# A change to a kernel

A Trainium2 kernel in raw Bass. Each change is traced through the code before it is run; then its result is given, and at the end why.

## The inputs

From the reference program:

~~~python
kernel_name = 'mk_adj_resnorm_d4_adj_r2_b1f5b5'
~~~

The reference program's inputs, by name, type and shape:

~~~text
x: float32 [128, 128, 128]
adj: float32 [128, 128, 128]
nodemask: float32 [128, 128]
L0_gnn_W: float32 [128, 128]
L0_gnn_bias: float32 [128]
L0_gnn_prelu_a: float32 []
L1_gnn_weight: float32 [128, 128]
L1_gnn_bias: float32 [128]
L2_gnn_weight: float32 [5, 128, 128]
L2_gnn_w_ih: float32 [384, 128]
L2_gnn_w_hh: float32 [384, 128]
L2_gnn_b_ih: float32 [384]
L2_gnn_b_hh: float32 [384]
L3_gnn_W1: float32 [5, 128, 256]
L3_gnn_b1: float32 [5, 256]
L3_gnn_W2: float32 [5, 256, 128]
L3_gnn_b2: float32 [5, 128]
L3_gnn_fusion_w: float32 [5]
~~~

## The kernel

This version passes the check below. Parts that the changes do not touch are left out, as marked.

~~~python
from contextlib import ExitStack
import concourse.bass as bass
from concourse import mybir
ALU = mybir.AluOpType
ACT = mybir.ActivationFunctionType
F32 = mybir.dt.float32
F32R = mybir.dt.float32r
F16 = mybir.dt.float16
AX_X = mybir.AxisListType.X
P = 128
EPS = 1e-5
RUNS = [[(0, 25)], [(0, 9)], [(0, 1), (9, 6)], [(6, 3), (12, 3)], [(3, 3), (9, 3)]]
SIZES = [sum(n for _, n in runs) for runs in RUNS]
OFFS = [sum(SIZES[:g]) for g in range(len(SIZES))]
SLOTS = sum(SIZES)
NODES = SIZES[0]
NG = len(RUNS)
SQ = [n * n for n in SIZES]
SQ_OFFS = [sum(SQ[:g]) for g in range(NG)]
def graph_stack_kernel(nc, x, adj, nodemask, w0, bias0, prelu_a, w1, bias1, gw, w_ih, w_hh,
                       b_ih, b_hh, l3_w1, l3_b1, l3_w2, l3_b2, fusion_w, out):
    B, N, D = x.shape
    L = gw.shape[0]
    G4 = 4
    STEPS_A = B // G4
    ITERS = B // (2 * G4)
    GC = 16
    STEPS_C = B // GC
    PAIRS = GC // 2
    ON_POOL = 8
    ON_ACT = GC - ON_POOL
    GATE = 3 * D
    HC = l3_w1.shape[2] // P
    CS = GC * SLOTS
    SMALL = 6 + NG + NG * HC
    assert N == P and D == P
    an_dram = nc.dram_tensor("an_dram", (B, sum(SQ)), F32, kind="Internal").ap()
    adj_nm = adj.rearrange("s n m -> n s m")
    x_nm = x.rearrange("s n d -> n s d")
    out_nm = out.rearrange("s n d -> n s d")
    ctx = ExitStack()
    with ctx:
        def sem(name):
            return ctx.enter_context(nc.semaphore(name))
        def sb(name, shape, dt=F32, scope=ctx):
            return scope.enter_context(nc.sbuf_tensor(name, shape, dt))
        x2 = sb("x2", [P, B * D])
# ... lines 48 to 56 left out
        nbn = sb("nbn", [P, 1])
# ... lines 58 to 70 left out
        psum = ctx.enter_context(nc.psum_tensor("psum", [P, 8 * 512], F32))
        bank = [psum[:, i * 512:(i + 1) * 512] for i in range(8)]
# ... lines 73 to 86 left out
        ADJ = [sb(f"adj{i}", [P, G4 * N], scope=sa) for i in range(4)]
        X0 = [sb(f"x0_{i}", [P, G4 * D], scope=sa) for i in range(4)]
        ADJT = [sb(f"adjT{i}", [P, G4 * N], scope=sa) for i in range(4)]
# ... lines 90 to 92 left out
        U = sb("u", [P, G4 * D], scope=sa)
        V = sb("v", [P, G4 * D], scope=sa)
# ... lines 95 to 101 left out
        VE0, VE1 = (sb(f"ve{i}", [P, G4], scope=sa) for i in range(2))
        RS0 = [sb(f"rs0_{i}", [P, G4], scope=sa) for i in range(2)]
        RS1 = [sb(f"rs1_{i}", [P, G4], scope=sa) for i in range(2)]
        sa.close()
        m2 = sb("m2", [P, B // 2 * 2 * SLOTS])
        n2 = sb("n2", [P, B // 2 * 2 * SLOTS])
        sbb = ExitStack()
        ADJR = [sb(f"adjr{s}", [P, G4 * N], scope=sbb) for s in range(2)]
        A16 = [sb(f"a16_{s}", [P, G4 * N], F16, scope=sbb) for s in range(2)]
        X2S = [sb(f"x2s{s}", [P, G4 * D], scope=sbb) for s in range(2)]
        HT = [sb(f"ht{s}", [P, G4 * N], scope=sbb) for s in range(2)]
        HT_HI = [sb(f"hth{s}", [P, G4 * N], F32R, scope=sbb) for s in range(2)]
        HT_LO = [sb(f"htl{s}", [P, G4 * N], F32R, scope=sbb) for s in range(2)]
        PT_HI = [sb(f"pth{s}", [P, G4 * N], F32R, scope=sbb) for s in range(2)]
        PT_LO = [sb(f"ptl{s}", [P, G4 * N], F32R, scope=sbb) for s in range(2)]
        HN_HI = [sb(f"hnh{s}", [P, G4 * D], F16, scope=sbb) for s in range(2)]
        HN_LO = [sb(f"hnl{s}", [P, G4 * D], F16, scope=sbb) for s in range(2)]
        RT = [sb(f"rt{s}", [P, G4 * N], scope=sbb) for s in range(2)]
        ZW = [sb(f"zw{s}", [P, G4 * N], scope=sbb) for s in range(2)]
        ZH = [sb(f"zh{s}", [P, G4 * N], scope=sbb) for s in range(2)]
        YB = [sb(f"yb{s}", [P, G4 * D], scope=sbb) for s in range(2)]
        STB = [sb(f"stb{s}", [P, G4 * 6], scope=sbb) for s in range(2)]
        MVB = [sb(f"mvb{s}", [P, G4 * 2], scope=sbb) for s in range(2)]
        VEB = [sb(f"veb{s}", [P, G4], scope=sbb) for s in range(2)]
        RSB = [sb(f"rsb{s}", [P, G4], scope=sbb) for s in range(2)]
        sbb.close()
        X3S = sb("x3s", [P, PAIRS * D])
        SP_T = sb("sp_t", [P, CS])
        HID = [sb(f"hid{c}", [P, CS]) for c in range(HC)]
        TT = sb("tt", [P, CS])
        TN = sb("tn", [P, PAIRS * P])
        OT = sb("ot", [P, CS])
        YO = sb("yo", [P, 2 * GC * D])
        STC = sb("stc", [P, GC * 6])
        MVC = sb("mvc", [P, 2 * GC * 2])
        VEC = sb("vec", [P, GC])
        RSC = sb("rsc", [P, 2 * GC])
        NMC = sb("nmc", [P, 2 * GC])
# ... lines 140 to 155 left out
        l3_ld = sem("l3_ld")
# ... lines 157 to 167 left out
        def sem2(name):
            return [sem(f"{name}{s}") for s in range(2)]
        b_ldx, b_lda, b_a16 = sem2("b_ldx"), sem2("b_lda"), sem2("b_a16")
        b_t0, b_h0 = sem2("b_t0"), sem2("b_h0")
        b_hnh, b_hnl, b_hth, b_htl = sem2("b_hnh"), sem2("b_hnl"), sem2("b_hth"), sem2("b_htl")
        b_at, b_ph, b_pl = sem2("b_at"), sem2("b_ph"), sem2("b_pl")
        b_R, b_I, b_Z = sem2("b_R"), sem2("b_I"), sem2("b_Z")
        b_r, b_t1, b_t2, b_z, b_n = sem2("b_r"), sem2("b_t1"), sem2("b_t2"), sem2("b_z"), sem2("b_n")
        b_zh, b_hn, b_q, b_h, b_tp = sem2("b_zh"), sem2("b_hn"), sem2("b_q"), sem2("b_h"), sem2("b_tp")
        b_ye, b_ym = sem2("b_ye"), sem2("b_ym")
        b_y, b_bs, b_mv, b_ve, b_rs, b_x3 = (sem2("b_y"), sem2("b_bs"), sem2("b_mv"), sem2("b_ve"),
                                             sem2("b_rs"), sem2("b_x3"))
        c_ldx, c_s, c_st = sem("c_ldx"), sem("c_s"), sem("c_st")
        c_h = [sem(f"c_h{c}") for c in range(HC)]
        c_rh = [sem(f"c_rh{c}") for c in range(HC)]
        c_t, c_tt, c_tts, c_n, c_tn = sem("c_t"), sem("c_tt"), sem("c_tts"), sem("c_n"), sem("c_tn")
        c_nm = sem("c_nm")
        c_yoh = sem("c_yoh")
        c_dev = sem("c_dev")
# ... lines 187 to 191 left out
        def steps_a(role):
            last_lag = 4
            total = STEPS_A + last_lag
            def peeled(k):
                role(k, k % 4, lambda lag: 0 <= k - lag < STEPS_A)
            return peeled, total
        def run_a(eng, role):
            peeled, total = steps_a(role)
            for k in range(4):
                peeled(k)
            with eng.Fori(1, STEPS_A // 4) as j:
                for m in range(4):
                    role(j * 4 + m, m, lambda lag: True)
            for k in range(STEPS_A, total):
                peeled(k)
        items = [(s, l) for l in range(L) for s in range(2)]
        W = G4 * N // 2
        lo_half, hi_half = slice(0, W), slice(W, 2 * W)
        def run_b(eng, half_step):
            n = len(items)
            def item(i, it):
                at = it + i // n
                if isinstance(at, int) and not 0 <= at < ITERS:
                    return None
                return (*items[i % n], at)
            def half(j, it):
                tails = [t if t and t[1] == L - 1 else None for t in (item(j - d, it) for d in (1, 3, 5))]
                half_step(item(j, it), item(j - 1, it), item(j + 1, it), tails)
            def body(it):
                for j in range(n):
                    half(j, it)
            half(-1, 0)
            body(0)
            with eng.Fori(1, ITERS - 1) as it:
                body(it)
            body(ITERS - 1)
            for j in range(5):
                half(n + j, ITERS - 1)
        def run_c(eng, step):
            for k in range(4):
                step(k, k % 2, lambda lag: k - lag >= 0)
            with eng.Fori(2, STEPS_C // 2) as j:
                for m in range(2):
                    step(j * 2 + m, m, lambda lag: True)
            for k in range(STEPS_C, STEPS_C + 3):
                step(k, k % 2, lambda lag: k - lag < STEPS_C)
        def wait_apart(eng, signal, value):
            eng.wait_ge(w_ident, 2)
            eng.wait_ge(signal, value)
        def slots(t, g):
            return t.rearrange("p (s c) -> p s c", c=SLOTS)[:, :, OFFS[g]:OFFS[g] + SIZES[g]]
        def slots2(lo, g):
            two = psum[:, lo * 512:(lo + 2) * 512].rearrange("p (b x) -> p b x", b=2)[:, :, 0:GC // 2 * SLOTS]
            return two.rearrange("p b (s c) -> p b s c", c=SLOTS)[:, :, :, OFFS[g]:OFFS[g] + SIZES[g]]
        def by_group(lo, g):
            c = GC * (OFFS[g] - NODES) if g else 0
            return bank[lo + (g > 0)][:, c:c + GC * SIZES[g]]
        def grp(t, g):
            return t[:, GC * OFFS[g]:GC * (OFFS[g] + SIZES[g])]
        def per_graph(ap, g):
            return ap.rearrange("p (s n) -> p s n", n=SIZES[g])
        def cols(t, i):
            return t[:, i * P:(i + 1) * P]
        def bc4(t):
            return t[:, :].unsqueeze(1).to_broadcast([P, G4, D])
        def v4(t):
            return t.rearrange("p (s d) -> p s d", s=G4)
        @block.sync
        def _(sp):
# ... lines 261 to 276 left out
            def load_a(k, m, has):
                if not has(0):
                    return
                if not (isinstance(k, int) and k < 4):
                    sp.wait_ge(a_w0, k - 3)
                sp.dma_start(v4(ADJ[m][:, :]), adj_nm[:, bass.ds(k * G4, G4), :]).then_inc(a_ld[m], 16)
                sp.dma_start(v4(X0[m][:, :]), x_nm[:, bass.ds(k * G4, G4), :]).then_inc(a_ld[m], 16)
            for k in range(4):
                load_a(k, k, lambda lag: True)
            sp.dma_start(adj25[:, :].rearrange("s (i j) -> s i j", i=NODES),
                         adj[:, 0:NODES, 0:NODES]).then_inc(w_ld_a25, 16)
            sp.dma_start(fw[:, :], fusion_w.partition_broadcast(P)).then_inc(w_ld_fw, 16)
            sp.dma_start(v1[:, :].rearrange("p (g e) -> p g e", g=NG),
# ... lines 290 to 295 left out
            def load_b(s, it):
                if not (isinstance(it, int) and it == 0):
                    sp.wait_ge(b_t0[s], it)
                    sp.wait_ge(b_hnl[s], L * it - (L - 1))
                    sp.wait_ge(b_a16[s], it)
                q = it * 2 + s
                sp.dma_start(X2S[s][:, :], x2[:, bass.ds(q * G4 * D, G4 * D)]).then_inc(b_ldx[s], 16)
                sp.dma_start(v4(ADJR[s][:, :]), adj_nm[:, bass.ds(q * G4, G4), :]).then_inc(b_lda[s], 16)
            sp.wait_ge(w_v, W_AN)
            sp.dma_start(an_dram, anT[:, :]).then_inc(an_st, 16)
# ... lines 306 to 314 left out
            for g in range(NG):
                at = 0
                for m0, cnt in RUNS[g]:
                    for par in range(2):
                        r, c = par * NODES + m0, par * SLOTS + OFFS[g]
                        sp.dma_start(m2v[r:r + cnt, :, c:c + SIZES[g]], an[g][at:at + cnt, par:B:2, :])\
                          .then_inc(l3_ld, 16)
                    at += cnt
                for par in range(2):
                    r = par * SLOTS + OFFS[g]
                    sp.dma_start(n2v[r:r + SIZES[g], :, r:r + SIZES[g]], an[g][:, par:B:2, :])\
                      .then_inc(l3_ld, 16)
            with sp.Fori(1, ITERS) as it:
                for s in range(2):
                    load_b(s, it)
            def step_c(k, m, has):
                if has(0):
                    if isinstance(k, int) and k == 0:
                        for s in range(2):
                            sp.wait_ge(b_x3[s], ITERS * G4)
                    else:
                        sp.wait_ge(c_s, k)
                    xv = x2[0:NODES, bass.ds(k * GC * D, GC * D)].rearrange("p (i t d) -> p i t d", t=2, d=D)
                    for par in range(2):
                        sp.dma_start(X3S[par * NODES:(par + 1) * NODES, :].rearrange("p (i d) -> p i d", d=D),
                                     xv[:, :, par, :]).then_inc(c_ldx, 16)
                if has(3):
                    sp.wait_ge(c_yoh, 2 * (k - 2))
                    sp.wait_ge(c_yop, k - 2)
                    h = (m + 1) % 2
                    sp.dma_start(out_nm[:, bass.ds((k - 3) * GC, GC), :],
                                 YO[:, h * GC * D:(h + 1) * GC * D].rearrange("p (s d) -> p s d", s=GC))\
                      .then_inc(c_out[h], 16)
            run_c(sp, step_c)
            for i in range(2):
                sp.wait_ge(c_out[i], 16 * (STEPS_C // 2))
        @block.gpsimd
        def _(pool):
            nc.gpsimd.memset(ident[:, :], 0.0).then_inc(w_ident, 1)
            pool.wait_ge(w_ident, 1)
# ... lines 355 to 362 left out
            def rstd(mv, ve, rs, n, s_mv, at, s_ve, s_rs):
                pool.wait_ge(s_mv, at)
                nc.gpsimd.tensor_tensor(ve[:, :], mv.rearrange("p (s t) -> p s t", t=2)[:, :, 1],
                                        eps[:, 0:n], ALU.add).then_inc(s_ve, 1)
                pool.wait_ge(s_ve, at)
                nc.gpsimd.tensor_tensor(rs, ve[:, :], half[:, 0:n], ALU.pow).then_inc(s_rs, 1)
            def step_a(k, m, has):
# ... lines 370 to 373 left out
                if has(2):
                    pool.wait_ge(a_x1, k - 1)
                    nc.gpsimd.tensor_tensor(v4(X1B[m % 2][:, :]), v4(X1[(m - 2) % 4][:, :]),
                                            bc4(bias1_bc), ALU.add).then_inc(a_x1b, 1)
                if has(3):
                    rstd(MV1[(m - 3) % 2][:, :], VE1, RS1[(m - 3) % 2][:, :], G4, a_mv1, k - 2, a_ve1, a_rs1)
# ... lines 380 to 384 left out
            for h in range(2):
                w = B // 2 * SLOTS
                nc.gpsimd.memset(n2[:, h * w:(h + 1) * w], 0.0).then_inc(n2_zero, 1)
                nc.gpsimd.memset(m2[:, h * w:(h + 1) * w], 0.0).then_inc(n2_zero, 1)
            def half_b(cur, prev, nxt, tails):
                if prev:
                    s, l, it = prev
                    n1 = it * L + l + 1
                    pool.wait_ge(b_z[s], n1)
                    nc.gpsimd.tensor_tensor(ZH[s][:, :], ZW[s][:, :], HT[s][:, :], ALU.mult)\
                      .then_inc(b_zh[s], 1)
                if nxt:
                    s, l, it = nxt
                    n1 = it * L + l + 1
                    pool.wait_ge(b_hth[s], n1)
                    if l == 0:
                        pool.wait_ge(b_h0[s], it + 1)
                    nc.gpsimd.tensor_tensor(HT_LO[s][:, :], HT[s][:, :], HT_HI[s][:, :].bitcast(F32),
                                            ALU.subtract).then_inc(b_htl[s], 1)
                if tails[0]:
                    s, l, it = tails[0]
                    q = it * 2 + s
                    wait_apart(pool, b_ye[s], it + 1)
                    nc.gpsimd.tensor_tensor(v4(YB[s][:, :]), v4(YB[s][:, :]),
                                            maskT[:, bass.ds(q * G4, G4)].unsqueeze(2).to_broadcast([P, G4, D]),
                                            ALU.mult).then_inc(b_ym[s], 1)
                    wait_apart(pool, b_ym[s], it + 1)
                    nc.gpsimd.tensor_tensor(YB[s][:, :], YB[s][:, :], x2[:, bass.ds(q * G4 * D, G4 * D)],
                                            ALU.add).then_inc(b_y[s], 1)
                if tails[1]:
                    s, l, it = tails[1]
                    rstd(MVB[s][:, :], VEB[s], RSB[s][:, :], G4, b_mv[s], it + 1, b_ve[s], b_rs[s])
            run_b(pool, half_b)
            def step_c(k, m, has):
                if has(3):
                    wait_apart(pool, c_rs, k - 2)
                    if has(5):
                        wait_apart(pool, c_out[(m + 1) % 2], (k - 3 - (m + 1) % 2) * 8)
                    c0, c1 = (m + 1) % 2 * GC + ON_ACT, (m + 1) % 2 * GC + GC
                    yo = YO[:, c0 * D:c1 * D].rearrange("p (s d) -> p s d", d=D)
                    nc.gpsimd.tensor_tensor(
                        yo, x2[:, bass.ds(((k - 3) * GC + ON_ACT) * D, ON_POOL * D)].rearrange("p (s d) -> p s d", d=D),
                        MVC[:, 2 * c0:2 * c1:2].unsqueeze(2).to_broadcast([P, ON_POOL, D]),
                        ALU.subtract).then_inc(c_dev, 1)
                    pool.wait_ge(c_dev, k - 2)
                    nc.gpsimd.tensor_tensor(yo, yo, RSC[:, c0:c1].unsqueeze(2).to_broadcast([P, ON_POOL, D]),
                                            ALU.mult).then_inc(c_yop, 1)
                if has(2) and has(4):
                    wait_apart(pool, c_yop, k - 3)
                    pool.wait_ge(c_yoh, 2 * (k - 3))
                if has(2):
                    rstd(MVC[:, m * GC * 2:(m + 1) * GC * 2], VEC, RSC[:, m * GC:(m + 1) * GC], GC,
                         c_mv, k - 1, c_ve, c_rs)
            run_c(pool, step_c)
        @block.scalar
        def _(act):
# ... lines 441 to 474 left out
            def split_x(s, it):
                act.wait_ge(b_ldx[s], 16 * it + 16)
                if not (isinstance(it, int) and it == 0):
                    act.wait_ge(b_at[s], it * L)
                nc.scalar.activation(HN_HI[s][:, :], X2S[s][:, :], ACT.Copy).then_inc(b_hnh[s], 1)
            def half_b(cur, prev, nxt, tails):
                if cur:
                    s, l, it = cur
                    act.wait_ge(b_at[s], it * L + l + 1)
                    nc.scalar.activation(PT_HI[s][:, :], bank[4 * s + 3][:, :], ACT.Copy)\
                      .then_inc(b_ph[s], 1)
                if prev:
                    s, l, it = prev
                    act.wait_ge(b_t2[s], 2 * (it * L + l + 1))
                    nc.scalar.activation(RT[s][:, hi_half], RT[s][:, hi_half], ACT.Tanh, bias=nbn[:, 0:1], scale=-1.0)\
                      .then_inc(b_n[s], 1)
                if nxt and nxt[1] == 0:
                    split_x(nxt[0], nxt[2])
                if cur:
                    s, l, it = cur
                    act.wait_ge(b_R[s], it * L + l + 1)
                    for part in (lo_half, hi_half):
                        nc.scalar.activation(RT[s][:, part], bank[4 * s + 0][:, part], ACT.Sigmoid,
                                             bias=brz[:, 0:1]).then_inc(b_r[s], 1)
                if nxt:
                    s, l, it = nxt
                    if l == 0:
                        act.wait_ge(b_t0[s], it + 1)
                        nc.scalar.activation(HT_HI[s][:, :], bank[4 * s + 2][:, :], ACT.Copy)\
                          .then_inc(b_hth[s], 1)
                    else:
                        act.wait_ge(b_h[s], 2 * (it * L + l))
                        nc.scalar.activation(HT_HI[s][:, :], HT[s][:, :], ACT.Copy).then_inc(b_hth[s], 1)
                if tails[0]:
                    s, l, it = tails[0]
                    act.wait_ge(b_tp[s], it * L + L)
                    nc.scalar.activation(YB[s][:, :], bank[4 * s + 0][:, :], ACT.Copy).then_inc(b_ye[s], 1)
                elif nxt and nxt[1] > 0:
                    s, l, it = nxt
                    act.wait_ge(b_tp[s], it * L + l)
                    nc.scalar.activation(HN_HI[s][:, :], bank[4 * s + 0][:, :], ACT.Copy)\
                      .then_inc(b_hnh[s], 1)
                if cur:
                    s, l, it = cur
                    n1 = it * L + l + 1
                    act.wait_ge(b_t2[s], 2 * n1 - 1)
                    nc.scalar.activation(RT[s][:, lo_half], RT[s][:, lo_half], ACT.Tanh, bias=nbn[:, 0:1], scale=-1.0)\
                      .then_inc(b_n[s], 1)
                    act.wait_ge(b_Z[s], n1)
                    nc.scalar.activation(ZW[s][:, :], bank[4 * s + 1][:, :], ACT.Sigmoid,
                                         bias=brz[:, 1:2]).then_inc(b_z[s], 1)
            act.wait_ge(w_v, W_BRZ)
            act.wait_ge(a_x2, STEPS_A)
            run_b(act, half_b)
            def apply_c(k, m, some):
                h = (m + 1) % 2
                for i in some:
                    c = h * GC + i
                    last = nc.scalar.activation(YO[:, c * D:(c + 1) * D],
                                                x2[:, bass.ds(((k - 3) * GC + i) * D, D)],
                                                ACT.Identity, bias=NMC[:, c:c + 1], scale=RSC[:, c:c + 1])
                last.then_inc(c_yoh, 1)
            def step_c(k, m, has):
                if has(1):
                    act.wait_ge(c_n, k)
                    nc.scalar.activation(TN[0:2 * SLOTS, :], psum[0:2 * SLOTS, 6 * 512:8 * 512], ACT.Copy)\
                      .then_inc(c_tn, 1)
                if has(0):
                    act.wait_ge(c_s, k + 1)
                    nc.scalar.activation(SP_T[:, :].rearrange("p (b x) -> p b x", b=2),
                                         psum[:, 0:2 * 512].rearrange("p (b x) -> p b x", b=2)[:, :, 0:CS // 2],
                                         ACT.Copy).then_inc(c_st, 1)
                if has(1):
                    act.wait_ge(c_o, k)
                    for g in range(NG):
                        nc.scalar.activation(slots(OT[:, :], g).rearrange("p (b s) c -> p b s c", b=2),
                                             slots2(6, g), ACT.Relu,
                                             bias=nwb2[:, g:g + 1], scale=nw[:, g:g + 1]).then_inc(c_ro, 1)
                if has(3):
                    wait_apart(act, c_nm, k - 2)
                    if has(5):
                        wait_apart(act, c_out[(m + 1) % 2], (k - 3 - (m + 1) % 2) * 8)
                    apply_c(k, m, range(ON_ACT // 2))
                if has(0):
                    act.wait_ge(c_h[0], k + 1)
                    for g in range(NG):
                        nc.scalar.activation(grp(HID[0], g), by_group(2, g), ACT.Relu,
                                             bias=b1T[:, g * HC:g * HC + 1]).then_inc(c_rh[0], 1)
                    act.wait_ge(c_t, k + 1)
                    nc.scalar.activation(slots(TT[:, :], 0), per_graph(by_group(0, 0), 0), ACT.Copy)\
                      .then_inc(c_tt, 1)
                if has(3):
                    apply_c(k, m, range(ON_ACT // 2, ON_ACT))
            for s in range(2):
                act.wait_ge(b_x3[s], ITERS * G4)
            run_c(act, step_c)
        @block.vector
        def _(dve):
            def norm(tile, st, mv, n, s_in, at, s_bs, s_mv):
                wait_apart(dve, s_in, at)
                for i in range(n):
                    last = nc.vector.bn_stats(st[:, 6 * i:6 * i + 6], tile[:, i * D:(i + 1) * D])
                last.then_inc(s_bs, 1)
                wait_apart(dve, s_bs, at)
                for i in range(n):
                    last = nc.vector.bn_aggr(mv[:, 2 * i:2 * i + 2], st[:, 6 * i:6 * i + 6])
                last.then_inc(s_mv, 1)
            def apply(dst, tile, mv, rs, n, s_rs, at, s_out):
                dve.wait_ge(s_rs, at)
                for i in range(n):
                    last = nc.vector.tensor_scalar(dst(i), tile[:, i * D:(i + 1) * D], mv[:, 2 * i:2 * i + 1],
                                                   rs[:, i:i + 1], ALU.subtract, ALU.mult)
                last.then_inc(s_out, 1)
# ... lines 588 to 596 left out
            def link(ins):
                count[0] += 1
                ins.then_inc(w_v, 1)
                dve.wait_ge(w_v, count[0])
# ... lines 601 to 681 left out
            def apply_some(tail, first_graph):
                s, l, it = tail
                wait_apart(dve, b_rs[s], it + 1)
                for i in range(first_graph, first_graph + G4 // 2):
                    nc.vector.tensor_scalar(x2[:, bass.ds(((it * 2 + s) * G4 + i) * D, D)], cols(YB[s], i),
                                            MVB[s][:, 2 * i:2 * i + 1], RSB[s][:, i:i + 1],
                                            ALU.subtract, ALU.mult).then_inc(b_x3[s], 1)
            def split_x(s, it):
                dve.wait_ge(b_lda[s], 16 * it + 16)
                nc.vector.tensor_scalar(A16[s][:, :], ADJR[s][:, :], 0.0, None, ALU.not_equal)\
                  .then_inc(b_a16[s], 1)
                dve.wait_ge(b_hnh[s], it * L + 1)
                nc.vector.tensor_tensor(HN_LO[s][:, :], X2S[s][:, :], HN_HI[s][:, :], ALU.subtract)\
                  .then_inc(b_hnl[s], 1)
            def gate_n(s, part, at):
                dve.wait_ge(b_r[s], at)
                nc.vector.scalar_tensor_tensor(RT[s][:, part], bank[4 * s + 2][:, part], bhh[:, 2:3],
                                               RT[s][:, part], ALU.add, ALU.mult).then_inc(b_t1[s], 1)
                dve.wait_ge(b_t1[s], at)
                nc.vector.tensor_tensor(RT[s][:, part], bank[4 * s + 3][:, part], RT[s][:, part], ALU.add)\
                  .then_inc(b_t2[s], 1)
            def blend(s, part, at):
                dve.wait_ge(b_n[s], at)
                nc.vector.scalar_tensor_tensor(RT[s][:, part], ZW[s][:, part], 1.0, RT[s][:, part],
                                               ALU.subtract, ALU.mult).then_inc(b_q[s], 1)
            def half_b(cur, prev, nxt, tails):
                if nxt and not cur:
                    split_x(nxt[0], nxt[2])
                if cur:
                    s, l, it = cur
                    n1 = it * L + l + 1
                    if l == 0:
                        dve.wait_ge(b_hth[s], n1)
                        if not (isinstance(it, int) and it == 0):
                            dve.wait_ge(b_tp[s], it * L)
                        nc.vector.tensor_copy(HT[s][:, :], bank[4 * s + 2][:, :]).then_inc(b_h0[s], 1)
                    else:
                        dve.wait_ge(b_hnh[s], n1)
                        nc.vector.tensor_tensor(HN_LO[s][:, :], bank[4 * s + 0][:, :], HN_HI[s][:, :],
                                                ALU.subtract).then_inc(b_hnl[s], 1)
                if prev:
                    s, l, it = prev
                    n1 = it * L + l + 1
                    gate_n(s, hi_half, 2 * n1)
                    dve.wait_ge(b_z[s], n1)
                    blend(s, lo_half, 2 * n1 - 1)
                if tails[2]:
                    apply_some(tails[2], 0)
                if cur:
                    s, l, it = cur
                    n1 = it * L + l + 1
                    dve.wait_ge(b_ph[s], n1)
                    nc.vector.tensor_tensor(PT_LO[s][:, :], bank[4 * s + 3][:, :],
                                            PT_HI[s][:, :].bitcast(F32), ALU.subtract).then_inc(b_pl[s], 1)
                if prev:
                    s, l, it = prev
                    n1 = it * L + l + 1
                    blend(s, hi_half, 2 * n1)
                    dve.wait_ge(b_zh[s], n1)
                    for part, at in ((lo_half, 2 * n1 - 1), (hi_half, 2 * n1)):
                        dve.wait_ge(b_q[s], at)
                        nc.vector.tensor_tensor(HT[s][:, part], RT[s][:, part], ZH[s][:, part], ALU.add)\
                          .then_inc(b_h[s], 1)
                if nxt and cur and nxt[1] == 0:
                    split_x(nxt[0], nxt[2])
                if tails[1]:
                    s, l, it = tails[1]
                    wait_apart(dve, b_y[s], it + 1)
                    for i in range(G4):
                        last = nc.vector.bn_stats(STB[s][:, 6 * i:6 * i + 6], cols(YB[s], i))
                    last.then_inc(b_bs[s], 1)
                if cur:
                    s, l, it = cur
                    n1 = it * L + l + 1
                    dve.wait_ge(b_hn[s], n1)
                    dve.wait_ge(b_I[s], n1)
                    gate_n(s, lo_half, 2 * n1 - 1)
                if tails[1]:
                    s, l, it = tails[1]
                    wait_apart(dve, b_bs[s], it + 1)
                    for i in range(G4):
                        last = nc.vector.bn_aggr(MVB[s][:, 2 * i:2 * i + 2], STB[s][:, 6 * i:6 * i + 6])
                    last.then_inc(b_mv[s], 1)
                if tails[2]:
                    apply_some(tails[2], G4 // 2)
            run_b(dve, half_b)
            def step_c(k, m, has):
                if has(2):
                    dve.wait_ge(c_f, k - 1)
                    if has(4):
                        dve.wait_ge(c_yop, k - 3)
                    for h in range(2):
                        w = GC // 2 * D
                        xs = x2[0:NODES, bass.ds(((k - 2) * 2 + h) * w, w)]
                        nc.vector.tensor_tensor(xs, psum[0:NODES, 2 * 512 + h * w:2 * 512 + (h + 1) * w], xs, ALU.add)\
                          .then_inc(c_x, 1)
                    wait_apart(dve, c_x, 2 * (k - 1))
                    for i in range(GC):
                        last = nc.vector.bn_stats(STC[:, 6 * i:6 * i + 6],
                                                  x2[:, bass.ds(((k - 2) * GC + i) * D, D)])
                    last.then_inc(c_bs, 1)
                    wait_apart(dve, c_bs, k - 1)
                    for i in range(GC):
                        last = nc.vector.bn_aggr(MVC[:, (m * GC + i) * 2:(m * GC + i) * 2 + 2],
                                                 STC[:, 6 * i:6 * i + 6])
                    last.then_inc(c_mv, 1)
                if has(1):
                    ov = OT[:, :].rearrange("p (s c) -> p s c", c=SLOTS)
                    dve.wait_ge(c_ro, NG * k)
                    done = 0
                    for g in range(1, NG):
                        at = OFFS[g]
                        for n0, cnt in RUNS[g]:
                            if done:
                                dve.wait_ge(c_add, (k - 1) * ADDS + done)
                            nc.vector.tensor_tensor(ov[:, :, n0:n0 + cnt], ov[:, :, n0:n0 + cnt],
                                                    ov[:, :, at:at + cnt], ALU.add).then_inc(c_add, 1)
                            at += cnt
                            done += 1
                if has(0):
                    dve.wait_ge(c_h[1], k + 1)
                    for g in range(NG):
                        nc.vector.tensor_scalar(grp(HID[1], g), by_group(4, g),
                                                b1T[:, g * HC + 1:g * HC + 2], 0.0, ALU.add, ALU.max)\
                          .then_inc(c_rh[1], 1)
                    dve.wait_ge(c_t, k + 1)
                    for g in range(1, NG):
                        last = nc.vector.tensor_copy(slots(TT[:, :], g), per_graph(by_group(0, g), g))
                    last.then_inc(c_tts, 1)
                if has(2):
                    dve.wait_ge(c_rs, k - 1)
                    nc.vector.scalar_tensor_tensor(NMC[:, m * GC:(m + 1) * GC],
                                                   MVC[:, m * GC * 2:(m + 1) * GC * 2:2], -1.0,
                                                   RSC[:, m * GC:(m + 1) * GC], ALU.mult, ALU.mult)\
                      .then_inc(c_nm, 1)
            run_c(dve, step_c)
        @block.tensor
        def _(pe):
# ... lines 820 to 837 left out
            def four(dst, lhs, rhs, signal):
                for i in range(G4):
                    last = mm(cols(dst, i), lhs(i), rhs(i), start=True, stop=True)
                last.then_inc(signal, 1)
# ... lines 842 to 861 left out
                    four(bank[2], lambda i: cols(YT0, i), lambda i: w0_sb[:, :], a_z0)
                if has(2):
                    pe.wait_ge(a_x1, k - 1)
                    mp = (m - 2) % 4
                    four(bank[3], lambda i: cols(X1[mp], i), lambda i: cols(ADJT[mp], i), a_y1)
            run_a(pe, step_a)
            def hi_passes(dst, w_h, w_l, col, h, start):
                mm(dst[:, :], w_h[:, col:col + P], h[:, :], start=start, stop=False)
                mm(dst[:, :], w_l[:, col:col + P], h[:, :], start=False, stop=False)
            def lo_pass(dst, w_h, col, lo, stop):
                return mm(dst[:, :], w_h[:, col:col + P], lo[:, :], start=False, stop=stop)
            def start(s, it):
                pe.wait_ge(b_ldx[s], 16 * it + 16)
                if not (isinstance(it, int) and it == 0):
                    pe.wait_ge(b_t1[s], 2 * L * it)
                for i in range(G4):
                    last = nc.tensor.transpose(cols(bank[4 * s + 2], i), cols(X2S[s], i), ident[:, :])
                last.then_inc(b_t0[s], 1)
            def half_b(cur, prev, nxt, tails):
                if nxt and not cur:
                    start(nxt[0], nxt[2])
                if cur:
                    s, l, it = cur
                    n1 = it * L + l + 1
                    g = l * GATE
                    b_r0, b_z1, b_n2, b_m3 = bank[4 * s:4 * s + 4]
                    if l == 0:
                        pe.wait_ge(b_a16[s], it + 1)
                    pe.wait_ge(b_hnh[s], n1)
                    if not (l == 0 and isinstance(it, int) and it == 0):
                        pe.wait_ge(b_t2[s], 2 * (it * L + l))
                    for i in range(G4):
                        mm(cols(b_m3, i), cols(HN_HI[s], i), cols(A16[s], i), start=i == 0, stop=False,
                           skip_group_check=True)
                    pe.wait_ge(b_hth[s], n1)
                    if l == 0:
                        pe.wait_ge(b_h0[s], it + 1)
                    hi_passes(b_n2, wh_hi, wh_lo, 2 * P, HT_HI[s], True)
                    pe.wait_ge(b_hnl[s], n1)
                    for i in range(G4):
                        last = mm(cols(b_m3, i), cols(HN_LO[s], i), cols(A16[s], i), start=False, stop=i == G4 - 1,
                                  skip_group_check=True)
                    last.then_inc(b_at[s], 1)
                    hi_passes(b_z1, wh_hi, wh_lo, P, HT_HI[s], True)
                    if l == 0 and not (isinstance(it, int) and it == 0):
                        pe.wait_ge(b_ye[s], it)
                    hi_passes(b_r0, wh_hi, wh_lo, 0, HT_HI[s], True)
                    pe.wait_ge(b_htl[s], n1)
                    lo_pass(b_r0, wh_hi, 0, HT_LO[s], False)
                    pe.wait_ge(b_ph[s], n1)
                    hi_passes(b_r0, wx_hi, wx_lo, g, PT_HI[s], False)
                    pe.wait_ge(b_pl[s], n1)
                    lo_pass(b_r0, wx_hi, g, PT_LO[s], True).then_inc(b_R[s], 1)
                    hi_passes(b_m3, wx_hi, wx_lo, g + 2 * P, PT_HI[s], True)
                    lo_pass(b_m3, wx_hi, g + 2 * P, PT_LO[s], True).then_inc(b_I[s], 1)
                    lo_pass(b_n2, wh_hi, 2 * P, HT_LO[s], True).then_inc(b_hn[s], 1)
                if nxt and cur and nxt[1] == 0:
                    start(nxt[0], nxt[2])
                if prev:
                    s, l, it = prev
                    n1 = it * L + l + 1
                    pe.wait_ge(b_r[s], 2 * n1)
                    for i in range(G4):
                        if i % 2 == 0:
                            pe.wait_ge(b_h[s], 2 * n1 - 1 + i // 2)
                        last = nc.tensor.transpose(cols(bank[4 * s], i), cols(HT[s], i), ident[:, :])
                    last.then_inc(b_tp[s], 1)
                if cur:
                    s, l, it = cur
                    hi_passes(b_z1, wx_hi, wx_lo, g + P, PT_HI[s], False)
                    lo_pass(b_z1, wh_hi, P, HT_LO[s], False)
                    lo_pass(b_z1, wx_hi, g + P, PT_LO[s], True).then_inc(b_Z[s], 1)
            pe.wait_ge(a_x2, STEPS_A)
            run_b(pe, half_b)
            W2 = 2 * SLOTS
            def step_c(k, m, has):
                if has(2):
                    pe.wait_ge(c_add, (k - 1) * ADDS)
                    for i in range(GC):
                        last = nc.tensor.transpose(psum[0:NODES, 2 * 512 + i * P:2 * 512 + (i + 1) * P],
                                                   OT[:, i * SLOTS:i * SLOTS + NODES], ident[:, :])
                    last.then_inc(c_f, 1)
                if has(1):
                    pe.wait_ge(c_tt, k)
                    pe.wait_ge(c_tts, k)
                    for i in range(PAIRS):
                        last = nc.tensor.transpose(psum[0:W2, 6 * 512 + i * P:6 * 512 + (i + 1) * P],
                                                   TT[:, i * W2:(i + 1) * W2], ident[:, :])
                    last.then_inc(c_n, 1)
                if has(0):
                    pe.wait_ge(c_ldx, 32 * k + 32)
                    for i in range(PAIRS):
                        c = i % (PAIRS // 2) * W2
                        last = mm(bank[i // (PAIRS // 2)][:, c:c + W2], X3S[0:2 * NODES, i * D:(i + 1) * D],
                                  m2[0:2 * NODES, bass.ds((k * PAIRS + i) * W2, W2)], start=True, stop=True)
                    last.then_inc(c_s, 1)
                if has(1):
                    pe.wait_ge(c_tn, k)
                    for i in range(PAIRS):
                        c = i % (PAIRS // 2) * W2
                        last = mm(bank[6 + i // (PAIRS // 2)][:, c:c + W2], TN[0:W2, i * P:(i + 1) * P],
                                  n2[0:W2, bass.ds(((k - 1) * PAIRS + i) * W2, W2)], start=True, stop=True)
                    last.then_inc(c_o, 1)
                if has(0):
                    pe.wait_ge(c_st, k + 1)
                    if has(2):
                        pe.wait_ge(c_x, 2 * (k - 1))
                    for c in range(HC):
                        for g in range(NG):
                            last = mm(by_group(2 + 2 * c, g), v1[:, (g * HC + c) * P:(g * HC + c + 1) * P],
                                      slots(SP_T[:, :], g), start=True, stop=True)
                        last.then_inc(c_h[c], 1)
                    for g in range(NG):
                        for c in range(HC):
                            pe.wait_ge(c_rh[c], NG * k + g + 1)
                            last = mm(by_group(0, g), v2[:, (g * HC + c) * P:(g * HC + c + 1) * P],
                                      grp(HID[c], g), start=c == 0, stop=c == HC - 1)
                    last.then_inc(c_t, 1)
            pe.wait_ge(l3_ld, 16 * L3_LOADS)
            for s in range(2):
                pe.wait_ge(b_x3[s], ITERS * G4)
            run_c(pe, step_c)
W_BRZ, W_FMX, W_DEG, W_AN, W_ALL = 2, 4, 9, 13, 16
ADDS = sum(len(r) for r in RUNS[1:])
L3_LOADS = 2 * sum(len(r) for r in RUNS) + 2 * NG
_INS = ['x', 'adj', 'nodemask', 'L0_gnn_W', 'L0_gnn_bias', 'L0_gnn_prelu_a', 'L1_gnn_weight', 'L1_gnn_bias',
        'L2_gnn_weight', 'L2_gnn_w_ih', 'L2_gnn_w_hh', 'L2_gnn_b_ih', 'L2_gnn_b_hh', 'L3_gnn_W1', 'L3_gnn_b1',
        'L3_gnn_W2', 'L3_gnn_b2', 'L3_gnn_fusion_w']
def kernel(**inputs):
# ... lines 991 to 996 left out
    for name in _INS:
# ... lines 998 to 1001 left out
        args.append(nc.dram_tensor(f"in_{name}_dram", a.shape, _mybir.dt.from_np(a.dtype), kind="ExternalInput").ap())
    shape = tuple(inputs['x'].shape)
    args.append(nc.dram_tensor("out_0_dram", shape, _mybir.dt.float32, kind="ExternalOutput").ap())
# ... lines 1005 to 1008 left out
~~~

## The check

Each version is built for the chip and then run in the instruction-level simulator with its race detector on. The run must end, and the outputs must be finite and agree with the reference within bounds. A version can fail by a data race, a semaphore race, a deadlock, NaN or inf, wrong values, a read of memory that it has not written, or a refusal by the build. The simulator fills memory that was never written with NaN and refuses most reads of bytes that still belong to an earlier tile. The race detector takes semaphore waits and drains, with what follows from them, as order. Queue order serves between TensorE's matmuls and transposes, except in the row-tile case below; on another engine it does not order a compute instruction's write after an earlier compute instruction's read, whatever the distance. It also counts as data races, when nothing orders them, two engines on one PSUM bank and 32-partition quadrant, reads included; two matmuls from different row tiles of one tiling mode into one bank and quadrant; and two Pool instructions in which different Q7 cores both read or both write the same 16 partitions, the cores being counted from each operand's start partition. A wait on an engine's compute instruction covers its earlier compute instructions. Most reads of SBUF or PSUM bytes last written under another tensor's name are refused, padding included.

## Change 1, to the kernel above

~~~diff
--- before.py
+++ after.py
@@ -105,10 +105,19 @@
         sa.close()
         m2 = sb("m2", [P, B // 2 * 2 * SLOTS])
         n2 = sb("n2", [P, B // 2 * 2 * SLOTS])
+        x2s_pair = sb("x2s", [P, 2 * G4 * D])
+        adjr_pair = sb("adjr", [P, 2 * G4 * N])
+        X2S = [x2s_pair[:, s * G4 * D:(s + 1) * G4 * D] for s in range(2)]
+        ADJR = [adjr_pair[:, s * G4 * N:(s + 1) * G4 * N] for s in range(2)]
+        X3S = [x2s_pair[:, :], adjr_pair[:, :]]
+        assert PAIRS * D == 2 * G4 * D and N == D
+        YB = [sb(f"yb{s}", [P, G4 * D]) for s in range(2)]
+        STB = [sb(f"stb{s}", [P, G4 * 6]) for s in range(2)]
+        MVB = [sb(f"mvb{s}", [P, G4 * 2]) for s in range(2)]
+        VEB = [sb(f"veb{s}", [P, G4]) for s in range(2)]
+        RSB = [sb(f"rsb{s}", [P, G4]) for s in range(2)]
         sbb = ExitStack()
-        ADJR = [sb(f"adjr{s}", [P, G4 * N], scope=sbb) for s in range(2)]
         A16 = [sb(f"a16_{s}", [P, G4 * N], F16, scope=sbb) for s in range(2)]
-        X2S = [sb(f"x2s{s}", [P, G4 * D], scope=sbb) for s in range(2)]
         HT = [sb(f"ht{s}", [P, G4 * N], scope=sbb) for s in range(2)]
         HT_HI = [sb(f"hth{s}", [P, G4 * N], F32R, scope=sbb) for s in range(2)]
         HT_LO = [sb(f"htl{s}", [P, G4 * N], F32R, scope=sbb) for s in range(2)]
@@ -119,13 +128,7 @@
         RT = [sb(f"rt{s}", [P, G4 * N], scope=sbb) for s in range(2)]
         ZW = [sb(f"zw{s}", [P, G4 * N], scope=sbb) for s in range(2)]
         ZH = [sb(f"zh{s}", [P, G4 * N], scope=sbb) for s in range(2)]
-        YB = [sb(f"yb{s}", [P, G4 * D], scope=sbb) for s in range(2)]
-        STB = [sb(f"stb{s}", [P, G4 * 6], scope=sbb) for s in range(2)]
-        MVB = [sb(f"mvb{s}", [P, G4 * 2], scope=sbb) for s in range(2)]
-        VEB = [sb(f"veb{s}", [P, G4], scope=sbb) for s in range(2)]
-        RSB = [sb(f"rsb{s}", [P, G4], scope=sbb) for s in range(2)]
         sbb.close()
-        X3S = sb("x3s", [P, PAIRS * D])
         SP_T = sb("sp_t", [P, CS])
         HID = [sb(f"hid{c}", [P, CS]) for c in range(HC)]
         TT = sb("tt", [P, CS])
@@ -177,7 +180,8 @@
         b_ye, b_ym = sem2("b_ye"), sem2("b_ym")
         b_y, b_bs, b_mv, b_ve, b_rs, b_x3 = (sem2("b_y"), sem2("b_bs"), sem2("b_mv"), sem2("b_ve"),
                                              sem2("b_rs"), sem2("b_x3"))
-        c_ldx, c_s, c_st = sem("c_ldx"), sem("c_s"), sem("c_st")
+        c_ldx = [sem(f"c_ldx{i}") for i in range(2)]
+        c_s, c_st = sem("c_s"), sem("c_st")
         c_h = [sem(f"c_h{c}") for c in range(HC)]
         c_rh = [sem(f"c_rh{c}") for c in range(HC)]
         c_t, c_tt, c_tts, c_n, c_tn = sem("c_t"), sem("c_tt"), sem("c_tts"), sem("c_n"), sem("c_tn")
@@ -327,25 +331,31 @@
             with sp.Fori(1, ITERS) as it:
                 for s in range(2):
                     load_b(s, it)
-            def step_c(k, m, has):
-                if has(0):
-                    if isinstance(k, int) and k == 0:
-                        for s in range(2):
-                            sp.wait_ge(b_x3[s], ITERS * G4)
-                    else:
-                        sp.wait_ge(c_s, k)
-                    xv = x2[0:NODES, bass.ds(k * GC * D, GC * D)].rearrange("p (i t d) -> p i t d", t=2, d=D)
-                    for par in range(2):
-                        sp.dma_start(X3S[par * NODES:(par + 1) * NODES, :].rearrange("p (i d) -> p i d", d=D),
-                                     xv[:, :, par, :]).then_inc(c_ldx, 16)
-                if has(3):
+            def load_c(k):
+                for s in range(2):
+                    sp.wait_ge(b_x3[s], (k + 1) * G4 * GC // (2 * G4))
+                xv = x2[0:NODES, k * GC * D:(k + 1) * GC * D].rearrange("p (i t d) -> p i t d", t=2, d=D)
+                for par in range(2):
+                    sp.dma_start(X3S[k % 2][par * NODES:(par + 1) * NODES, :].rearrange("p (i d) -> p i d", d=D),
+                                 xv[:, :, par, :]).then_inc(c_ldx[k % 2], 16)
+            for s in range(2):
+                sp.wait_ge(b_t0[s], ITERS)
+                sp.wait_ge(b_hnl[s], L * (ITERS - 1) + 1)
+            load_c(0)
+            for s in range(2):
+                sp.wait_ge(b_a16[s], ITERS)
+            load_c(1)
+            for k in range(STEPS_C + 3):
+                if k + 2 < STEPS_C:
+                    sp.wait_ge(c_s, k + 1)
+                    load_c(k + 2)
+                if k >= 3:
                     sp.wait_ge(c_yoh, 2 * (k - 2))
                     sp.wait_ge(c_yop, k - 2)
-                    h = (m + 1) % 2
-                    sp.dma_start(out_nm[:, bass.ds((k - 3) * GC, GC), :],
+                    h = (k + 1) % 2
+                    sp.dma_start(out_nm[:, (k - 3) * GC:(k - 2) * GC, :],
                                  YO[:, h * GC * D:(h + 1) * GC * D].rearrange("p (s d) -> p s d", s=GC))\
                       .then_inc(c_out[h], 16)
-            run_c(sp, step_c)
             for i in range(2):
                 sp.wait_ge(c_out[i], 16 * (STEPS_C // 2))
         @block.gpsimd
@@ -486,7 +496,7 @@
                 if prev:
                     s, l, it = prev
                     act.wait_ge(b_t2[s], 2 * (it * L + l + 1))
-                    nc.scalar.activation(RT[s][:, hi_half], RT[s][:, hi_half], ACT.Tanh, bias=nbn[:, 0:1], scale=-1.0)\
+                    nc.scalar.activation(bank[4 * s + 2][:, hi_half], RT[s][:, hi_half], ACT.Tanh, bias=nbn[:, 0:1], scale=-1.0)\
                       .then_inc(b_n[s], 1)
                 if nxt and nxt[1] == 0:
                     split_x(nxt[0], nxt[2])
@@ -518,7 +528,7 @@
                     s, l, it = cur
                     n1 = it * L + l + 1
                     act.wait_ge(b_t2[s], 2 * n1 - 1)
-                    nc.scalar.activation(RT[s][:, lo_half], RT[s][:, lo_half], ACT.Tanh, bias=nbn[:, 0:1], scale=-1.0)\
+                    nc.scalar.activation(bank[4 * s + 2][:, lo_half], RT[s][:, lo_half], ACT.Tanh, bias=nbn[:, 0:1], scale=-1.0)\
                       .then_inc(b_n[s], 1)
                     act.wait_ge(b_Z[s], n1)
                     nc.scalar.activation(ZW[s][:, :], bank[4 * s + 1][:, :], ACT.Sigmoid,
@@ -566,7 +576,7 @@
                 if has(3):
                     apply_c(k, m, range(ON_ACT // 2, ON_ACT))
             for s in range(2):
-                act.wait_ge(b_x3[s], ITERS * G4)
+                act.wait_ge(b_tp[s], ITERS * L)
             run_c(act, step_c)
         @block.vector
         def _(dve):
@@ -702,7 +712,8 @@
                   .then_inc(b_t2[s], 1)
             def blend(s, part, at):
                 dve.wait_ge(b_n[s], at)
-                nc.vector.scalar_tensor_tensor(RT[s][:, part], ZW[s][:, part], 1.0, RT[s][:, part],
+                n = bank[4 * s + 2][:, part]
+                nc.vector.scalar_tensor_tensor(n, ZW[s][:, part], 1.0, n,
                                                ALU.subtract, ALU.mult).then_inc(b_q[s], 1)
             def half_b(cur, prev, nxt, tails):
                 if nxt and not cur:
@@ -740,7 +751,7 @@
                     dve.wait_ge(b_zh[s], n1)
                     for part, at in ((lo_half, 2 * n1 - 1), (hi_half, 2 * n1)):
                         dve.wait_ge(b_q[s], at)
-                        nc.vector.tensor_tensor(HT[s][:, part], RT[s][:, part], ZH[s][:, part], ALU.add)\
+                        nc.vector.tensor_tensor(HT[s][:, part], bank[4 * s + 2][:, part], ZH[s][:, part], ALU.add)\
                           .then_inc(b_h[s], 1)
                 if nxt and cur and nxt[1] == 0:
                     split_x(nxt[0], nxt[2])
@@ -865,6 +876,14 @@
                     mp = (m - 2) % 4
                     four(bank[3], lambda i: cols(X1[mp], i), lambda i: cols(ADJT[mp], i), a_y1)
             run_a(pe, step_a)
+            W2 = 2 * SLOTS
+            def support(k, m):
+                pe.wait_ge(c_ldx[m], 16 * (k - m) + 32)
+                for i in range(PAIRS):
+                    c = i % (PAIRS // 2) * W2
+                    last = mm(bank[i // (PAIRS // 2)][:, c:c + W2], X3S[m][0:2 * NODES, i * D:(i + 1) * D],
+                              m2[0:2 * NODES, bass.ds((k * PAIRS + i) * W2, W2)], start=True, stop=True)
+                last.then_inc(c_s, 1)
             def hi_passes(dst, w_h, w_l, col, h, start):
                 mm(dst[:, :], w_h[:, col:col + P], h[:, :], start=start, stop=False)
                 mm(dst[:, :], w_l[:, col:col + P], h[:, :], start=False, stop=False)
@@ -873,7 +892,7 @@
             def start(s, it):
                 pe.wait_ge(b_ldx[s], 16 * it + 16)
                 if not (isinstance(it, int) and it == 0):
-                    pe.wait_ge(b_t1[s], 2 * L * it)
+                    pe.wait_ge(b_h[s], 2 * L * it)
                 for i in range(G4):
                     last = nc.tensor.transpose(cols(bank[4 * s + 2], i), cols(X2S[s], i), ident[:, :])
                 last.then_inc(b_t0[s], 1)
@@ -915,17 +934,22 @@
                     hi_passes(b_m3, wx_hi, wx_lo, g + 2 * P, PT_HI[s], True)
                     lo_pass(b_m3, wx_hi, g + 2 * P, PT_LO[s], True).then_inc(b_I[s], 1)
                     lo_pass(b_n2, wh_hi, 2 * P, HT_LO[s], True).then_inc(b_hn[s], 1)
-                if nxt and cur and nxt[1] == 0:
-                    start(nxt[0], nxt[2])
                 if prev:
                     s, l, it = prev
                     n1 = it * L + l + 1
+                    if not cur:
+                        pe.wait_ge(l3_ld, 16 * L3_LOADS)
+                        pe.wait_ge(b_ye[0], ITERS)
+                        pe.wait_ge(b_z[0], ITERS * L)
+                        support(0, 0)
                     pe.wait_ge(b_r[s], 2 * n1)
                     for i in range(G4):
                         if i % 2 == 0:
                             pe.wait_ge(b_h[s], 2 * n1 - 1 + i // 2)
                         last = nc.tensor.transpose(cols(bank[4 * s], i), cols(HT[s], i), ident[:, :])
                     last.then_inc(b_tp[s], 1)
+                if nxt and cur and nxt[1] == 0:
+                    start(nxt[0], nxt[2])
                 if cur:
                     s, l, it = cur
                     hi_passes(b_z1, wx_hi, wx_lo, g + P, PT_HI[s], False)
@@ -933,7 +957,6 @@
                     lo_pass(b_z1, wx_hi, g + P, PT_LO[s], True).then_inc(b_Z[s], 1)
             pe.wait_ge(a_x2, STEPS_A)
             run_b(pe, half_b)
-            W2 = 2 * SLOTS
             def step_c(k, m, has):
                 if has(2):
                     pe.wait_ge(c_add, (k - 1) * ADDS)
@@ -944,17 +967,15 @@
                 if has(1):
                     pe.wait_ge(c_tt, k)
                     pe.wait_ge(c_tts, k)
+                    if not has(2):
+                        pe.wait_ge(b_h[1], 2 * ITERS * L)
+                        pe.wait_ge(b_t2[1], 2 * ITERS * L)
                     for i in range(PAIRS):
                         last = nc.tensor.transpose(psum[0:W2, 6 * 512 + i * P:6 * 512 + (i + 1) * P],
                                                    TT[:, i * W2:(i + 1) * W2], ident[:, :])
                     last.then_inc(c_n, 1)
-                if has(0):
-                    pe.wait_ge(c_ldx, 32 * k + 32)
-                    for i in range(PAIRS):
-                        c = i % (PAIRS // 2) * W2
-                        last = mm(bank[i // (PAIRS // 2)][:, c:c + W2], X3S[0:2 * NODES, i * D:(i + 1) * D],
-                                  m2[0:2 * NODES, bass.ds((k * PAIRS + i) * W2, W2)], start=True, stop=True)
-                    last.then_inc(c_s, 1)
+                if has(0) and has(1):
+                    support(k, m)
                 if has(1):
                     pe.wait_ge(c_tn, k)
                     for i in range(PAIRS):
@@ -964,6 +985,11 @@
                     last.then_inc(c_o, 1)
                 if has(0):
                     pe.wait_ge(c_st, k + 1)
+                    if not has(1):
+                        pe.wait_ge(b_h[0], 2 * ITERS * L)
+                        pe.wait_ge(b_t2[0], 2 * ITERS * L)
+                        pe.wait_ge(b_ye[1], ITERS)
+                        pe.wait_ge(b_z[1], ITERS * L)
                     if has(2):
                         pe.wait_ge(c_x, 2 * (k - 1))
                     for c in range(HC):
@@ -977,9 +1003,6 @@
                             last = mm(by_group(0, g), v2[:, (g * HC + c) * P:(g * HC + c + 1) * P],
                                       grp(HID[c], g), start=c == 0, stop=c == HC - 1)
                     last.then_inc(c_t, 1)
-            pe.wait_ge(l3_ld, 16 * L3_LOADS)
-            for s in range(2):
-                pe.wait_ge(b_x3[s], ITERS * G4)
             run_c(pe, step_c)
 W_BRZ, W_FMX, W_DEG, W_AN, W_ALL = 2, 4, 9, 13, 16
 ADDS = sum(len(r) for r in RUNS[1:])
~~~

### Trace

1. Hunks, in order.
- Allocation: `x2s_pair` and `adjr_pair` become whole tensors. X2S and ADJR are views of their halves, and X3S is the list of the two pairs. YB, STB, MVB, VEB and RSB leave the `sbb` scope, and the old x3s goes.
- Semaphores: `c_ldx` becomes two.
- Sync: `load_c` replaces the loop role `step_c`, fully unrolled, with new waits.
- Scalar: both Tanh writes go to `bank[4 * s + 2]` instead of RT. The wait before `run_c` becomes `b_tp`.
- Vector: `blend` works in place on bank 4s+2, and the final add reads it.
- Tensor: `support` is split out and called early. `start` waits on `b_h` and moves after the transposes of HT. Waits are added in `step_c` and the joint wait before `run_c` is removed.

2. Allocation. X2S[0] is columns 0..511 and X2S[1] is 512..1023 of "x2s". X3S[0] is all 1024 columns under the same name, so the reads by `support` see bytes written under that name by `load_c`. PAIRS*D = 8*128 = 1024 matches. The C branch grows by about 8 KiB (pairs 8, YB 4 and small tiles, less x3s 4), while the `sbb` branch has the same tiles as before. The total depends on left-out lines (partly left out: kernel, step_a) and cannot be formed.

3. Sync loads. Does `load_c(0)` overwrite X2S while it is being read? Its readers are the PE transposes, ACT `split_x` and DVE `split_x`. The waits `b_t0[s] >= ITERS` and `b_hnl[s] >= L*(ITERS-1)+1` cover PE and DVE. The HN_LO subtract waited for `b_hnh`, so ACT's read is covered as well. For ADJR, `b_a16[s] >= ITERS` covers its only printed reader. For k=2, `c_s >= 1` covers the matmuls on X3S[0]. `b_x3` for k=0 is 1*4*16/8 = 8: two iterations of four graphs for each s, which is graphs 0..15. Closed.

4. `c_ldx` counts: k=0 gives 16*0+32 = 32; k=1, m=1 gives 16*0+32 = 32 on the other semaphore; k=2, m=0 gives 64; k=3, m=1 gives 64. Each load adds 2*16, and the next load into the same slot waits for `c_s`, which follows the previous wait. No wait can be met by the wrong DMA.

5. Does moving `start` close a cycle? In half j with next layer 0, `start(s)` now follows the HT transposes, which wait for `b_h[s]` of prev. DVE's adds for prev need `b_n` (ACT's tanh hi, issued before HT_HI), `b_zh` (Pool, from the `b_z` of half j-1), and `b_ph` for cur (ACT's first instruction). None needs `b_t0`. ACT's `b_t0` wait comes after the R sigmoids, so those still supply `b_r`. `start` waits for `b_h[s] >= 2*L*it`, exactly the count that prev's last layer reaches. No cycle.

6. Is bank 4s+2 free when PE rewrites it? For l>0, `hi_passes(b_n2, ...)` follows `b_hth[s]`, whose ACT instruction waited for `b_h[s] >= 2*(it*L+l)`, after the last add read bank 4s+2. For l=0, `start` has the `b_h` wait. The PE side closes.

7. Operand legality of the tanh, blend and add: ScalarE and VectorE may write PSUM in fp32, and one tensor input of `blend` is PSUM (`n`) with ZW in SBUF. The add has one PSUM input and ZH in SBUF. The Trainium skill's PSUM page allows at most one PSUM tensor input to a VectorE instruction, so these are legal.

8. Can the two halves of bank 4s+2 be touched by ACT and DVE together? A half is W = 4*128/2 = 256 fp32 columns, or 1 KiB, so `lo_half` and `hi_half` lie in one 2 KiB bank on all partitions. The skill's PSUM page says any two engines on one bank and quadrant collide, disjoint columns included. Order must therefore hold between halves as well, not only inside one.

9. Take s=0, l=0, it=0 (n1=1), half 0. DVE runs `gate_n(0, lo_half, 1)`, bringing `b_t2` to 1. ACT's lo tanh waits for `b_t2[0] >= 1` and writes bank 2, columns 0..255, then raises `b_n` to 1. In half 1, DVE does its cur work for s=1 (waiting on `b_hth[1]`, raised by ACT in half 0 before that tanh), then `gate_n(0, hi_half, 2)`. Its wait is `b_r[0] >= 2`, both increments of which come from the sigmoids, also before the tanh. Its first instruction reads `bank[2][:, hi_half]`.

10. Does another wait order that read after the lo tanh? DVE's wait on `b_n` is in `blend`, after `gate_n`, and `b_z` is waited for after `gate_n` too. The tails are absent here, and their later waits (`b_y`, `b_bs`, `b_rs`) carry no edge from this tanh. In the other direction, the lo tanh waits only for `b_t2 >= 1`, which the lo gate already meets. The write of bank 2 lo and the read of bank 2 hi are unordered. Before the change the tanh wrote RT in SBUF, where the halves were disjoint bytes.

11. A second pair in half 1: after `b_t2[0]` = 2, ACT writes the hi tanh into bank 2. DVE meanwhile runs `blend(s, lo_half, 1)`, which needs only `b_n >= 1` and `b_z >= 1`, and which reads and writes bank 2 lo. Nothing orders these two. They are both released right behind the same DVE sequence, and the pair recurs for every item and for bank 6.

12. Remaining places. `support(0, 0)` writes banks 0 and 1: bank 0 was last read for s=0 under `b_ye[0]`, bank 1 under `b_z[0]`, both waited for. Banks 2 and 3 get `b_h[0]`, `b_t2[0]`; banks 4 and 5 get `b_ye[1]`, `b_z[1]`; 6 and 7 get `b_h[1]`, `b_t2[1]`. These waits close them.

13. Weighing: loads, semaphore counts, the moved `start` and phase C's bank handover hold on the printed lines. The tanh in PSUM leaves ACT and DVE in one bank without order, from the first item on; a detector that goes by semaphore order meets it on any schedule. The forecast is a data race of the PSUM bank kind, early in phase B: lo tanh against the hi gate, or hi tanh against the lo blend.

Verdict before the run: it fails with a data race (chance of passing: 4 in 100).

### Result

The version failed with a data race.

~~~text
PsumBankConflict: PSUM bank conflict (core 0): DVE READ(psum) and the earlier Activation WRITE(psum) both use PSUM bank 2, partitions 0-31, and nothing orders them: the earlier instruction is Activation instruction #244 and engine DVE is only synchronized with Activation instructions through #243.
Prior Instruction I-1082 : ACT Activation wait:S[b_t20]>=1 out=[dt.float32@psum_set+1024:[[4096, 128], [1, 256]]] in=[dt.float32@rt0_set:[[512, 128], [1, 256]], dt.float32@nbn_set:[[1, 128], [1, 1]], -1, 0] func=ActivationFunctionType.Tanh  update:S[b_n0]++1
Current Instruction I-2383 : DVE TensorScalarPtr wait:S[b_r0]>=2 out=[dt.float32@rt0_set+256:[[512, 128], [1, 256]]] in=[dt.float32@psum_set+1280:[[4096, 128], [1, 256]], dt.float32@smallT_set+5:[[21, 128], [1, 1]], dt.float32@rt0_set+256:[[512, 128], [1, 256]]] op0=AluOpType.add reverse0=False op1=AluOpType.mult reverse1=False apply_transpose=False is_tensor_scalar_addr=False is_scalar_tensor_tensor=True is_tensor_tensor_scan=False negate_second_output=False  update:S[b_t10]++1
~~~

## Trying a fix

Steps 9 and 10 found this: I-1082 is the lo tanh, released by `b_t20` >= 1; I-2383 is the hi gate, released by `b_r0` >= 2, with Activation known only through #243. Step 11's pair needs order too: `b_n` waits before the hi gate and lo blend.

~~~diff
--- before.py
+++ after.py
@@ -734,7 +734,8 @@
                     s, l, it = prev
                     n1 = it * L + l + 1
+                    dve.wait_ge(b_n[s], 2 * n1 - 1)
                     gate_n(s, hi_half, 2 * n1)
                     dve.wait_ge(b_z[s], n1)
-                    blend(s, lo_half, 2 * n1 - 1)
+                    blend(s, lo_half, 2 * n1)
                 if tails[2]:
                     apply_some(tails[2], 0)
~~~

The lo tanh now ends before the hi gate, and the hi tanh before the lo blend, for both streams. No cycle appears: the lo tanh needs only the earlier lo gate; the hi tanh needs `PT_HI`, whose `b_at` inputs DVE supplies before the `prev` block. Counts stay unchanged. Remaining risk lies in the shifted allocation against phase A's partly left-out code and in the early handover to phase C, so passing is likely but not certain. Chance of passing: 79 in 100.

The patched version passed the check.

The run confirms that the two waits on `b_n` order both pairs, for both streams; the patched version was not run on a chip. The patch cures the fault and keeps the tanh in PSUM, giving up the overlaps of lo tanh with hi gate and hi tanh with lo blend. "needs only the earlier lo gate" is false: Activation's queue also puts the tanh behind the `HT_HI` copy, which waits for `b_t0` or `b_h`, and behind a `YB` or `HN_HI` copy where there is one, which waits for `b_tp`. No cycle follows, because the Vector instructions that these signals need all stand before the new wait of the next half.

## Why change 1 failed

The deciding rule is in the message and in the Trainium skill's PSUM page: two engines on one bank and quadrant collide, even at disjoint columns. Before the change the tanh wrote RT in SBUF, where the halves are disjoint bytes and need no order between them.

A chip would be harmed when the accesses overlap: the page gives error 1004 and wrong read data.

The trace in hindsight. The forecast before the first run was right, and steps 8 to 10 decided it. Step 11's second pair, hi tanh against lo blend, was never reported, because the failing run stopped at the first; the patched version orders it as well, and no run tested that wait alone. The patched version keeps every line of the change; it adds one wait and raises the count that the lo blend waits for. So the loads, `c_ldx` counts, moved `start` and handover waits of steps 3 to 6 and 12 stand under the check. Step 2's space total rested on left-out lines; the failing version ran in the simulator, so it did fit.

To carry over. When a change moves per-half results from SBUF into PSUM, check order between the halves by bank and quadrant: waits that order each half separately do not order one engine's access to one half against another engine's access to the other half in the same bank and quadrant, reads included.
